# A change to a kernel

A Trainium2 kernel in raw Bass for eight cores. Each change is traced through the code before it is run; then its result is given, and at the end why.

## The inputs

From the reference program:

~~~python
kernel_name = 'mk_decoder_preln_d2_seqx_r4_160f4c'
~~~

The reference program's inputs, by name, type and shape, before any split over the cores:

~~~text
x: float32 [8, 256, 256]
ctx_768: float32 [8, 256, 192]
mask_BxS2_bk0: bool [8, 256]
L0_attn_in_proj_w: float32 [1024, 256]
L0_attn_conv_w: float32 [512, 4]
L0_attn_conv_b: float32 [512]
L0_attn_x_proj_w: float32 [96, 512]
L0_attn_dt_proj_w: float32 [512, 64]
L0_attn_dt_proj_b: float32 [512]
L0_attn_A_log: float32 [512, 16]
L0_attn_D: float32 [512]
L0_attn_conv_w_b: float32 [512, 4]
L0_attn_conv_b_b: float32 [512]
L0_attn_x_proj_w_b: float32 [96, 512]
L0_attn_dt_proj_w_b: float32 [512, 64]
L0_attn_dt_proj_b_b: float32 [512]
L0_attn_A_b_log: float32 [512, 16]
L0_attn_D_b: float32 [512]
L0_attn_out_proj_w: float32 [256, 512]
L0_xattn_ln1_g: float32 [256]
L0_xattn_ln1_b: float32 [256]
L0_xattn_ln2_g: float32 [192]
L0_xattn_ln2_b: float32 [192]
L0_xattn_Wq: float32 [256, 256]
L0_xattn_bq: float32 [256]
L0_xattn_Wk: float32 [192, 256]
L0_xattn_bk: float32 [256]
L0_xattn_Wv: float32 [192, 256]
L0_xattn_bv: float32 [256]
L0_xattn_Wo: float32 [256, 256]
L0_xattn_bo: float32 [256]
L0_ffn_weight: float32 [256, 256]
L1_attn_W_DQ: float32 [256, 32]
L1_attn_b_DQ: float32 [32]
L1_attn_W_UQ: float32 [32, 1024]
L1_attn_b_UQ: float32 [1024]
L1_attn_W_DKV: float32 [256, 32]
L1_attn_b_DKV: float32 [32]
L1_attn_W_UK: float32 [32, 1024]
L1_attn_b_UK: float32 [1024]
L1_attn_W_UV: float32 [32, 1024]
L1_attn_b_UV: float32 [1024]
L1_attn_W_QR: float32 [32, 256]
L1_attn_b_QR: float32 [256]
L1_attn_W_KR: float32 [256, 32]
L1_attn_b_KR: float32 [32]
L1_attn_W_O: float32 [1024, 256]
L1_attn_b_O: float32 [256]
L1_xattn_ln_x_g: float32 [192]
L1_xattn_ln_x_b: float32 [192]
L1_xattn_ln_l_g: float32 [256]
L1_xattn_ln_l_b: float32 [256]
L1_xattn_qn_g: float32 [64]
L1_xattn_kn_g: float32 [64]
L1_xattn_Wq: float32 [256, 256]
L1_xattn_Wkv: float32 [512, 192]
L1_xattn_Wlkv: float32 [512, 256]
L1_xattn_Wo: float32 [256, 256]
L1_xattn_bo: float32 [256]
L1_ffn_U1: float32 [256, 64]
L1_ffn_V1: float32 [64, 1024]
L1_ffn_b1: float32 [1024]
L1_ffn_U2: float32 [1024, 64]
L1_ffn_V2: float32 [64, 256]
L1_ffn_b2: float32 [256]
~~~

## The kernel

This version passes the check below. Parts that the changes do not touch are left out, as marked.

~~~python
from contextlib import ExitStack
import concourse.bass as bass
from concourse import mybir
F32 = mybir.dt.float32
U8 = mybir.dt.uint8
BF16 = mybir.dt.bfloat16
ALU = mybir.AluOpType
ACT = mybir.ActivationFunctionType
AX_X = mybir.AxisListType.X
P = 128
NCORES = 8
SEQ, DM = 256, 256
T = SEQ // P
EPS = 1e-5
BANK = 512
DIN, NSTATE, TAPS, RANK = 512, 16, 4, 64
# ... lines 17 to 24 left out
STEPS = 2 * NSTATE
# ... lines 26 to 30 left out
LAG = 3
D_STEPS = (2, 3, 5, 7)
DC = 192
CK = (P, DC - P)
# ... lines 35 to 56 left out
CONTEXT = (("lcols", (P, NLCOLS)), ("ctx", (P, T, DC)), ("wk0", (P, 2, E0)), ("wv0", (P, 2, E0)), ("wq0", (P, 2, E0)),
           ("wq0t", (P, 2, DM)), ("wo0", (P, 2, DM)), ("wkv1", (P, 2, 2 * DM)), ("out_w", (P, CH, DM)))
# ... lines 59 to 78 left out
def made_before(step, vector):
    return sum(by_vector(k) == vector for k in range(step))
def state_of(step):
    d = step // NSTATE
    place = made_before(step, by_vector(step)) - made_before(d * NSTATE, by_vector(step))
# ... lines 84 to 100 left out
SEMAPHORES = """vv x_in head_in in_x_in in_z_in proj_in_0 proj_in_1 context_in layers_in rows_in mask_in
# ... lines 102 to 106 left out
    decay_ready inject_pool inject_act injected scanned c_mm read_dve read_pool y_summed
    spare_mm spare_saved gate_ready gated gated_turned gated_act gated_dve k1c_mm k1c_saved v1c_saved k1c_turned k1c_t_saved outproj_mm
# ... lines 109 to 116 left out
def decoder_kernel(nc, dram):
    with ExitStack() as stack:
# ... lines 119 to 126 left out
        lcols, ctx_sb, wk0, wv0, wq0, wq0t, wo0, wkv1 = (w[n] for n in "lcols ctx wk0 wv0 wq0 wq0t wo0 wkv1".split())
# ... lines 128 to 137 left out
        ones = sb("ones", [P, P])
# ... lines 139 to 170 left out
        c1_t = sb("c1_t", [P, 2, SEQ])
        context_kv = carve(sb("context_kv", [P, 4 * SEQ]), (("k0_t", (P, 2, SEQ)), ("v0_t", (P, 2, SEQ))))
        after_diag = carve(xc_region, (("gq_t", (P, 2, SEQ)), ("vo", (P, T, DM))))
# ... lines 174 to 176 left out
        k0_t, v0_t, gq_t, vo = context_kv["k0_t"], context_kv["v0_t"], after_diag["gq_t"], after_diag["vo"]
# ... lines 178 to 191 left out
        scales = sb("scales", [P, 4])
# ... lines 193 to 222 left out
        CB, SPARE = BK[6], BK[7]
# ... lines 224 to 252 left out
        SPARE_JOBS = (("du_0", (4,)), ("du_1", (6,)), ("qb", (8,)), ("c_turn", (10,)), ("k0", (12, 12, 13, 14)),
                      ("v0", (16, 16, 17, 18)), ("gq", (20, 20, 21, 22)), ("kb", (24, 24)), ("vo", (26, 26, 27, 28)))
        JOBS = [*(name for name, _ in SPARE_JOBS), "ternary"]
        FILLED = {step: (name, steps) for name, steps in SPARE_JOBS for step in steps}
        EMPTIED = {min(steps[-1] + DBUF, STEPS - 1): name for name, steps in SPARE_JOBS}
        def job(name):
            return JOBS.index(name)
# ... lines 260 to 289 left out
        def _(pool):
            pool.memset(half_c[:, :], -0.5).then_inc(s["consts"], 1)
            pool.memset(ones[:, :], 1.0).then_inc(s["consts"], 1)
# ... lines 293 to 313 left out
            def inject_turned(step):
                d, n = step // NSTATE, state_of(step)
                if step == NSTATE:
                    pool.wait_ge(s["bt_saved"], 2)
                    pool.wait_ge(s["spare_saved"], job("du_1") + 1)
# ... lines 319 to 338 left out
            for step in range(STEPS):
                if step + 2 < STEPS and not by_scalar(step + 2):
# ... lines 341 to 352 left out
            pool.wait_ge(s["scanned"], counted(STEPS - 1))
            pool.tensor_tensor(buv_rep[:, :, :], ones[:, 0:LAT].unsqueeze(1).broadcast_to([P, NH, LAT]),
                               lcols[:, COLS["buv"][0]:COLS["buv"][0] + NH].unsqueeze(2).broadcast_to([P, NH, LAT]), ALU.mult).then_inc(s["w_lat"], 1)
            pool.wait_ge(s["injected"], counted(STEPS - 1))
# ... lines 357 to 359 left out
            pool.wait_ge(s["y_summed"], STEPS + 1)
# ... lines 361 to 375 left out
            pool.wait_ge(s["rows_in"], 16)
            add_bias(0, "bo0")
            pool.wait_ge(s["bias_folded"], 1)
            add_bias(2, "bo")
            for quad in (1, 2):
                pool.wait_ge(s["rinv"], quad + 1)
                for r in range(4):
                    p_row = pexp_of(quad)[:, r * SEQ:(r + 1) * SEQ]
                    pool.tensor_scalar(p_row, p_row, rinv[:, r % 2, 2 * quad + r // 2:2 * quad + r // 2 + 1], 1.0, ALU.mult, ALU.mult).then_inc(s["p_normed_pool"], 1)
            add_bias(3, "bo1")
            for head in range(H1):
                quad = PAIRS + head
                pool.wait_ge(s["rinv"], quad + 1)
                for t in range(T if head < H1 - 1 else 1):
                    p_row = pexp_of(quad)[:, t * 2 * SEQ:(t + 1) * 2 * SEQ]
                    pool.tensor_scalar(p_row, p_row, rinv[:, t, head:head + 1], 1.0, ALU.mult, ALU.mult).then_inc(s["p_normed_pool"], 1)
            inverse_root(4)
            add_bias(4, "b2")
        @block.scalar
        def _(act):
            act.preload_act_table_set("exp_and_others")
            act.wait_ge(s["head_in"], 16)
            act.activation(a_exp[:, :, :], cols[:, :, C_ALOG:NCOLS], ACT.Exp).then_inc(s["a_exped"], 1)
            act.wait_ge(s["m_turned"], 1)
            act.activation(norm_t[:, 0, :], BK[6][:, 0:SEQ], ACT.Copy).then_inc(s["norm_t_saved"], 1)
            act.preload_act_table(ACT.Silu)
            act.wait_ge(s["pads"], 2 * CH + 1)
            def conv_first(d, c):
                at = PAD * 2 if d else 0
                act.activation(xc[d][:, c, :], xpad[c][:, at:at + SEQ], ACT.Identity, bias=cols[:, d, C_CONVB + c:C_CONVB + c + 1],
                               scale=cols[:, d, C_CONVW + TAPS * c:C_CONVW + TAPS * c + 1]).then_inc(s["conv_first"], 1)
            def conv_silu(d, c):
                act.wait_ge(s["conv_sum"], d * CH + c + 1)
                act.activation(xc[d][:, c, :], xc[d][:, c, :], ACT.Silu).then_inc(s["xc_ready"], 1)
            def softplus(d, h):
                act.wait_ge(s["dt_mm"], 2 * d + h + 1)
                act.activation(half(delta[d], h), half(DT[d], h), ACT.Exp).then_inc(s["vv"],1); act.wait_ge(s["vv"],2*d+h+1); act.activation(half(delta[d], h), half(delta[d], h), ACT.Ln, bias=1.0).then_inc(s["delta_ready"], 1)
            for c in range(CH):
                act.wait_ge(s["inproj_mm"], c + 1)
                conv_first(0, c)
                conv_first(1, c)
            for c in range(CH):
                conv_silu(0, c)
            act.wait_ge(s["xproj_mm"], 1)
            act.activation(xdbl[0:XD, 0, :], BK[6][0:XD, 0:SEQ], ACT.Copy).then_inc(s["xdbl_saved"], 1)
            for c in range(CH):
                conv_silu(1, c)
            act.preload_act_table_set("natural_log_exp_and_others")
            for d in range(2):
                for h in range(2):
                    softplus(d, h)
            act.preload_act_table_set("exp_and_others")
            def copy(dst, src, **more):
                return act.activation(dst, src, ACT.Identity if more else ACT.Copy, **more)
            def copy_scaled(dst, src, scale):
                return act.activation(dst, src, ACT.Copy, scale=scale)
            def spare(name):
                act.wait_ge(s["spare_mm"], job(name) + 1)
                if name == "c_turn":
                    for dst, g, b in ((c0_t, "ln2_g", "ln2_b"), (c1_t, "lnx_g", "lnx_b")):
                        for c in range(2):
                            n = CK[c]
                            last = copy(dst[0:n, c, :], SPARE[0:n, c * SEQ:(c + 1) * SEQ], scale=col(g, c, n), bias=col(b, c, n))
                elif name in ("du_0", "du_1"):
                    h = ("du_0", "du_1").index(name)
                    last = copy(du_t[1][:, :, 2 * h * P:(2 * h + 2) * P], SPARE.rearrange("p (t e) -> p t e", t=T))
                elif name in ("k0", "v0"):
                    dst, bias = {"k0": (k0_t, "bk"), "v0": (v0_t, "bv")}[name]
                    for e in range(2):
                        last = copy(dst[:, e, :], SPARE[:, e * SEQ:(e + 1) * SEQ], bias=col(bias, e))
                elif name == "gq":
                    act.wait_ge(s["gq_scaled"], 1)
                    for c in range(2):
                        last = act.activation(gq_t[:, c, :], SPARE[:, c * SEQ:(c + 1) * SEQ], ACT.Copy, scale=g_sc[:, c:c + 1])
                elif name == "qb":
                    for e in range(2):
                        copy(qb[:, e:e + 1], SPARE[:, e:e + 1], bias=col("bq", e))
                    last = copy(bkv_twice[:, :], SPARE[:, 2:3])
                elif name == "kb":
                    last = act.activation(kb_row[:, :], SPARE[0:1, 0:SEQ], ACT.Copy, scale=sc_attn0)
# ... lines 456 to 462 stand in the diff
                if step >= INJ:
                    act.wait_ge(s["injected"], counted(step - INJ))
                if d:
                    act.wait_ge(s["spare_saved"], job("du_1") + 1)
                    act.wait_ge(s["bt_saved"], 2)
                else:
                    act.wait_ge(s["du_t_saved"], 2)
                for t in range(T):
                    last = copy_scaled(inject[:, step % INJ, :].rearrange("p (t e) -> p t e", t=T)[:, t, :], du_t[d][:, t, :], bt[:, d, t, n:n + 1])
                last.then_inc(s["inject_act"], 1)
            act.wait_ge(s["a_ready"], 1)
            for step in range(STEPS):
                d, n = divmod(step, NSTATE)
                if by_scalar(step):
                    inject_turned(step)
                lo, hi = (1, SEQ) if d == 0 else (0, SEQ - 1)
                if step in EMPTIED:
                    spare(EMPTIED[step])
                if step == 9:
                    act.wait_ge(s["c_shifted"], 1)
                    for t in range(T):
                        copy(c_norm[:, t, :], ctx_sb[:, t, :], scale=c_rstd[:, t:t + 1], bias=c_shift[:, t:t + 1]).then_inc(s["c_normed"], 1)
                if n < DBUF:
                    act.wait_ge(s["strip"], DBUF * d + n + 1)
                if step >= DBUF:
                    act.wait_ge(s["scanned"], counted(step - DBUF))
                for c in range(CH):
                    at = c * NSTATE + state_of(step)
                    if n == 0 and c % 2 == 0:
                        act.wait_ge(s["delta_ready"], 2 * d + c // 2 + 1)
                    last = act.activation(chunks(decay[step % DBUF])[:, c, lo:hi], chunks(delta[d])[:, c, lo:hi], ACT.Exp,
                                          scale=a_neg[:, d, at:at + 1])
                    if step == 0 and c % 2:
                        last.then_inc(s["decay_ready"], 1)
                if step:
                    last.then_inc(s["decay_ready"], 1)
            act.preload_act_table(ACT.Silu)
            act.wait_ge(s["z_saved"], 2)
            for h in range(2):
                act.activation(half(gate, h), half(gate, h), ACT.Silu).then_inc(s["gate_ready"], 1)
            act.preload_act_table_set("natural_log_exp_and_others")
            act.wait_ge(s["layers_in"], 16)
            act.activation(tern[:, 0, :], wf.rearrange("p c n -> p (c n)"), ACT.Abs, accum_out=scales[:, 0:1]).then_inc(s["abs_done"], 1)
            spare("ternary")
            act.wait_ge(s["gated_turned"], 1)
            copy(gated[:, 0, :, :].rearrange("p c k -> p (c k)"), half(D[2], 0)).then_inc(s["gated_act"], 1)
            def inverse_root(n, t):
                twice = n in (0, 3)
                act.wait_ge(s["moments"], T * n + t + 1)
                act.activation(var[:, t:t + 1], moments[:, t, 1:2], ACT.Ln, scale=1.0 + EPS if twice else 1.0,
                               bias=eps_c[:, 1:2] if twice else eps_c[:, 0:1]).then_inc(s["var"], 1)
                act.wait_ge(s["var"], T * n + t + 1)
                act.activation(rstd[:, t:t + 1], var[:, t:t + 1], ACT.Exp, scale=-0.5).then_inc(s["rstd"], 1)
            act.wait_ge(s["consts"], 4)
            for t in range(T):
                inverse_root(0, t)
            act.wait_ge(s["k1c_mm"], 1)
            copy(k1c[:, :, :].rearrange("p t d -> p (t d)"), SPARE)
            act.activation(c_sq[:, :], SPARE, ACT.Square).then_inc(s["k1c_saved"], 1)
            def turned(n, g=None, b=None):
                act.wait_ge(s["turned"], T * n + 1)
                if g is None:
                    act.activation(x_t[:, :, 0:P], BK[4][:, 0:2 * P].rearrange("p (c k) -> p c k", c=2), ACT.Copy).then_inc(s["turned_act"], 1)
                else:
                    act.activation(x_t[:, 0, 0:P], BK[4][:, 0:P], ACT.Identity, scale=col(g), bias=col(b))
                    act.activation(x_t[:, 1, 0:P], BK[4][:, P:2 * P], ACT.Identity, scale=col(g, 1), bias=col(b, 1)).then_inc(s["turned_act"], 1)
            def exps(quad, sp, n, keys):
                if quad >= PAIRS:
                    act.wait_ge(s["max_scaled"], quad - PAIRS + 1)
                if 2 <= quad < PAIRS + 2:
                    act.wait_ge(s["p_turned"], quad - 1)
                for r in range(n):
                    if quad < PAIRS:
                        act.wait_ge(s["neg_ready"], quad + 1)
                    c, h = (r % 2, 2 * quad + r // 2) if quad < PAIRS else (r, quad - PAIRS)
                    scale = 1.0 if quad < PAIRS else q_rms[:, c, h:h + 1]
                    act.activation(pexp_of(quad)[:, r * keys:(r + 1) * keys], sp[:, r * keys:(r + 1) * keys], ACT.Exp, scale=scale,
                                   bias=negm_of(quad)[:, r:r + 1], accum_out=rsum[:, c, h:h + 1]).then_inc(s["pexp"], 1)
            def heads_out(products, bank):
                act.wait_ge(s["pv_mm"], products)
# ... lines 543 to 551 left out
            act.wait_ge(s["k1c_mm"], 2)
            copy(v1[:, 0:2, :].rearrange("p t d -> p (t d)"), BK[4]).then_inc(s["v1c_saved"], 1)
# ... lines 554 to 556 left out
            copy(k1_t[:, :, 0:SEQ], SPARE.rearrange("p (c k) -> p c k", c=2)).then_inc(s["k1c_t_saved"], 1)
# ... lines 558 to 630 left out
        def _(pe):
            def rows_times(dst, src_t, weight, lo=0, n=DM, kp=(P, P)):
                for t in range(T):
                    for c in range(2):
                        last = pe.matmul(dst[:, t * n:(t + 1) * n], src_t[0:kp[c], c, t * P:(t + 1) * P], weight[0:kp[c], c, lo:lo + n],
                                         start=c == 0, stop=c == 1)
                return last
            def cols_times(dst, weight, src_t, kp=(P, P)):
                for e in range(2):
                    for c in range(2):
                        last = pe.matmul(dst[:, e * SEQ:(e + 1) * SEQ], weight[0:kp[c], c, e * P:(e + 1) * P], src_t[0:kp[c], c, :],
                                         start=c == 0, stop=c == 1)
                return last
            spin = ones[:, :].bitcast(BF16)
# ... lines 645 to 652 left out
                        last = pe.transpose(banks[c][0:n, at + t * P:at + (t + 1) * P], src[:, t, c * P:c * P + n], ident[:, :])
                return last
            pe.wait_ge(s["consts"], 2)
            keep_warm(22, BK[6])
            pe.wait_ge(s["head_in"], 16)
            for c in range(2):
                for t in range(T):
                    pe.wait_ge(s["m_normed"], t + 1)
                    last = pe.transpose(BK[6 + c][:, t * P:(t + 1) * P], m_norm[:, t, c * P:(c + 1) * P], ident[:, :])
                last.then_inc(s["m_turned"], 1)
            pe.wait_ge(s["in_x_in"], 16)
            pe.wait_ge(s["norm_t_saved"], 2)
            pe.wait_ge(s["pads"], 2 * CH + 1)
            for m in range(CH):
                if m == 2:
                    pe.wait_ge(s["conv_first"], 2)
                for c in range(2):
                    last = pe.matmul(xpad[m][:, PAD:PAD + SEQ], in_x[:, c, m * P:(m + 1) * P], norm_t[:, c, :], start=c == 0, stop=c == 1)
                last.then_inc(s["inproj_mm"], 1)
            for sums, n in ((1, 6), (2, 6), (3, 6)):
                pe.wait_ge(s["conv_sum"], sums)
                keep_warm(n, BK[6])
            def x_proj(d):
                if d:
                    pe.wait_ge(s["xdbl_saved"], d)
                for c in range(CH):
                    pe.wait_ge(s["xc_ready"], d * CH + c + 1)
                    last = pe.matmul(BK[6][0:XD, 0:SEQ], xp_w[:, d, c, :], xc[d][:, c, :], start=c == 0, stop=c == CH - 1)
                last.then_inc(s["xproj_mm"], 1)
            def dt_proj(dst, d, c):
                return pe.matmul(dst, dt_w[0:ONES_ROW + 1, d, c * P:(c + 1) * P], xdbl[0:ONES_ROW + 1, d, :], start=True, stop=True)
            def b_turned(d):
                pe.wait_ge(s["xdbl_saved"], d + 1)
                if d:
                    pe.wait_ge(s["bt_saved"], d)
                for t in range(T):
                    at = (d * T + t) * 2 * NSTATE
                    last = pe.transpose(SPARE[:, at:at + 2 * NSTATE], xdbl[RANK:RANK + 2 * NSTATE, d, t * P:(t + 1) * P],
                                        ident[RANK:RANK + 2 * NSTATE, RANK:RANK + 2 * NSTATE])
                last.then_inc(s["bt_mm"], 1)
            def dt_products(d):
                for h in range(2):
                    for c in range(2 * h, 2 * h + 2):
                        last = dt_proj(DT[d][:, c * SEQ:(c + 1) * SEQ], d, c)
                    last.then_inc(s["dt_mm"], 1)
            pe.wait_ge(s["proj_in_0"], 32)
            x_proj(0)
            pe.wait_ge(s["xdbl_saved"], 1)
            dt_products(0)
            b_turned(0)
            for sums in (5, 7):
                pe.wait_ge(s["conv_sum"], sums)
                keep_warm(4, BK[6])
            pe.wait_ge(s["proj_in_1"], 32)
            x_proj(1)
            pe.wait_ge(s["xdbl_saved"], 2)
            pe.wait_ge(s["conv_sum"], 2 * CH)
            dt_products(1)
            def spare_begins(name):
                k = job(name)
                if k:
                    pe.wait_ge(s["spare_saved"], k)
                if name == "qb":
                    pe.wait_ge(s["context_in"], 16)
                elif name == "c_turn":
                    pe.wait_ge(s["c_normed"], T)
                elif name in ("du_0", "du_1"):
                    pe.wait_ge(s["du_ready"], 2 + ("du_0", "du_1").index(name) + 1)
                elif name == "ternary":
                    pe.wait_ge(s["abs_done"], 1)
            def spare_whole(name):
                spare_begins(name)
                if name == "c_turn":
                    last = turn_rows((SPARE, SPARE), c_norm, DC)
                elif name in ("du_0", "du_1"):
                    last = du_turn(1, ("du_0", "du_1").index(name), SPARE)
                elif name == "qb":
                    for e in range(2):
                        for c in range(2):
                            pe.matmul(SPARE[:, e:e + 1], wq0[:, c, e * P:(e + 1) * P], col("ln1_b", c), start=c == 0, stop=c == 1)
# ... lines 733 to 739 stand in the diff
                dst = SPARE[:, a * SEQ:(a + 1) * SEQ]
                if name in ("k0", "v0"):
                    weight = {"k0": wk0, "v0": wv0}[name]
                    return pe.matmul(dst, weight[0:CK[c], c, a * P:(a + 1) * P], c0_t[0:CK[c], c, :], start=c == 0, stop=c == 1)
                if name == "gq":
                    return pe.matmul(dst, wq0t[:, c, a * P:(a + 1) * P], k0_t[:, c, :], start=c == 0, stop=c == 1)
                if name == "kb":
                    return pe.matmul(SPARE[0:1, 0:SEQ], qb[:, i:i + 1], k0_t[:, i, :], start=i == 0, stop=i == 1)
                return pe.matmul(dst, v0_t[:, c, a * P:(a + 1) * P], wo0[:, c, :], start=c == 0, stop=c == 1)
            def spare_with(step):
                name, steps = FILLED[step]
                if len(steps) == 1:
                    spare_whole(name)
                    return
                if step == steps[0]:
                    spare_begins(name)
                for i in range(len(steps)):
                    if steps[i] == step:
                        last = spare_product(name, i)
                if step == steps[-1]:
                    last.then_inc(s["spare_mm"], 1)
            def c_row(step):
                k = made_before(step, True)
                if k:
                    pe.wait_ge(s["read_dve"], k)
                at = RANK + NSTATE + state_of(step)
                pe.matmul(CB[:, 0:SEQ], ident[RANK:RANK + 2 * NSTATE, at:at + 1].broadcast_to([2 * NSTATE, P]),
                          xdbl[RANK:RANK + 2 * NSTATE, step // NSTATE, :], start=True, stop=True).then_inc(s["c_mm"], 1)
            def du_turn(d, h, bank):
                for t in range(T):
                    for i in range(2):
                        last = pe.transpose(bank[:, t * 2 * P + i * P:t * 2 * P + (i + 1) * P], chunks(du[d])[:, 2 * h + i, t * P:(t + 1) * P], ident[:, :])
                return last
            def injected(step, lo, hi):
                for c in range(lo, hi):
                    for t in range(T):
                        last = pe.transpose(INJECT[step % 2][:, c * SEQ + t * P:c * SEQ + (t + 1) * P],
                                            inject[:, step % INJ, t * DIN + c * P:t * DIN + (c + 1) * P], ident[:, :])
                last.then_inc(s["injected"], 1)
            def inject_step(step):
                if by_scalar(step):
                    pe.wait_ge(s["inject_act"], injected_by(step, True))
                else:
                    pe.wait_ge(s["inject_pool"], injected_by(step, False))
                if step == 1:
                    pe.wait_ge(s["delta_ready"], 4)
                else:
                    pe.wait_ge(s["scanned"], counted(step - 2))
                injected(step, 0, CH)
            def summed(step, t):
                for c in range(CH):
                    last = pe.matmul(half(Y, t)[:, c * P:(c + 1) * P], chunks(readout[:, step % RO, :])[:, c, t * P:(t + 1) * P], ident[:, :],
                                     start=False, stop=step == STEPS - 1, is_transpose=True, skip_group_check=True)
                return last
            def sum_step(step):
                if by_vector(step):
                    pe.wait_ge(s["read_dve"], made_before(step + 1, True))
                else:
                    pe.wait_ge(s["read_pool"], made_before(step + 1, False))
                for t in range(T):
                    last = summed(step, t)
                last.then_inc(s["y_summed"], 1)
            def z_product(t, c):
                last = pe.matmul(half(Y, t), norm_t[:, c, t * P:(t + 1) * P], in_z[:, c, :], start=c == 0, stop=c == 1)
                if c == 1:
                    last.then_inc(s["z_mm"], 1)
            pe.wait_ge(s["in_z_in"], 16)
            for h in range(2):
                pe.wait_ge(s["du_ready"], h + 1)
                du_turn(0, h, half(D[1], h)).then_inc(s["du_turned"], 1)
                if h == 0:
                    z_product(0, 0)
            z_product(0, 1)
            b_turned(1)
            for h in range(2):
                pe.wait_ge(s["inject_pool"], h + 1)
                pe.wait_ge(s["du_t_saved"], 2)
                injected(0, 2 * h, 2 * h + 2)
                z_product(1, h)
            def y_begins():
                pe.wait_ge(s["z_saved"], 2)
                for t in range(T):
                    pe.matmul(half(Y, t), spin[:, 0::2], spin.unsqueeze(1).broadcast_to([P, 2, SEQ]), start=True, stop=False, skip_group_check=True)
            def x_times_d(c):
                for t in range(T):
                    for d in range(2):
                        pe.matmul(half(Y, t)[:, c * P:(c + 1) * P], xc[d][:, c, t * P:(t + 1) * P], d_diag[:, d, c, :], start=False, stop=False, skip_group_check=True)
            for step in range(STEPS):
                if step + 1 < STEPS:
                    inject_step(step + 1)
                if by_vector(step):
                    c_row(step)
                if step == 2:
                    y_begins()
                    pe.wait_ge(s["diag_ready"], 2)
                if step >= LAG:
                    sum_step(step - LAG)
                if step in D_STEPS:
# ... lines 838 to 848 stand in the diff
                for c in range(CH):
                    last = pe.transpose(half(D[2], t)[:, c * P:(c + 1) * P], gated_t[:, t * DIN + c * P:t * DIN + (c + 1) * P], ident[:, :])
                last.then_inc(s["gated_turned"], 1)
            for t in range(T):
                if t == 0:
                    pe.wait_ge(s["gated_act"], 1)
                else:
                    pe.wait_ge(s["gated_dve"], 1)
                for c in range(CH):
                    last = pe.matmul(BK[2 + t][:, 0:DM], gated[:, t, c, :], out_w[:, c, :], start=c == 0, stop=c == CH - 1)
                last.then_inc(s["outproj_mm"], 1)
            def turn(n):
                for t in range(T):
                    pe.wait_ge(s["normed"], T * n + t + 1)
                    for c in range(2):
                        last = pe.transpose(BK[4 + t][:, c * P:(c + 1) * P], nrm[:, t, c * P:(c + 1) * P], ident[:, :])
                    last.then_inc(s["turned"], 1)
            def tile_turned(n, t):
                if t == 0:
# ... lines 868 to 875 stand in the diff
            for t in range(T):
                tile_turned(0, t)
                for c in range(2):
                    last = pe.matmul(BK[t][:, 0:SEQ], x_t[:, c, t * P:(t + 1) * P], gq_t[:, c, :], start=False, stop=c == 1,
                                     skip_group_check=True)
                last.then_inc(s["score0"], 1)
            def context_values(t):
                for c in range(2):
                    last = pe.matmul(BK[4][:, t * DM:(t + 1) * DM], c1_t[0:CK[c], c, t * P:(t + 1) * P], wkv1[0:CK[c], c, DM:2 * DM],
                                     start=c == 0, stop=c == 1)
                return last
            context_values(0)
            pe.wait_ge(s["k1c_saved"], 1)
            for c in range(T):
                pe.wait_ge(s["exp0"], c + 1)
                for k in range(2):
                    last = pe.transpose(BK[6 + k][:, c * P:(c + 1) * P],
                                        pe_[:, 0, c * SEQ + k * P:c * SEQ + (k + 1) * P], ident[:, :])
            last.then_inc(s["p0_turned"], 1)
            keep_warm(5, BK[2])
            pe.wait_ge(s["p0_act"], 1)
            pe.wait_ge(s["p0_dve"], 1)
            p0 = p_t[:, 0, 0:2 * SEQ].rearrange("p (k q) -> p k q", k=2)
            for t in range(T):
                for k in range(2):
                    last = pe.matmul(BK[2 + t][:, 0:DM], p0[:, k, t * P:(t + 1) * P], vo[:, k, :], start=k == 0, stop=k == 1)
                last.then_inc(s["out0_mm"], 1)
            context_values(1).then_inc(s["k1c_mm"], 1)
            pe.wait_ge(s["k1c_normed"], 1)
            turn_rows((SPARE, SPARE), k1c).then_inc(s["k1c_turned"], 1)
            pe.wait_ge(s["x_added"], 2 * T)
            for h in range(NH):
                at = h * (LAT + 1)
                last = pe.matmul(BK[2][QROW:QROW + LAT + 1, at:at + LAT + 1], uq_t[:, h, :], uk_t[:, h, :], start=True, stop=True)
            last.then_inc(s["fold_mm"], 1)
            pe.wait_ge(s["v1c_saved"], 1)
            turn(1)
            keep_warm(2, BK[3])
            pe.wait_ge(s["tern_ready"], 1)
            for t in range(T):
                tile_turned(1, t)
                for c in range(2):
                    last = pe.matmul(BK[t][:, 0:DM], x_t[:, c, t * P:(t + 1) * P], wf[:, c, :], start=c == 0, stop=c == 1)
                last.then_inc(s["ffn0_mm"], 1)
            for h in range(NH):
                at = h % 4 * LAT
                last = pe.matmul(BK[6][at:at + LAT, h // 4 * DM:(h // 4 + 1) * DM], uv_t[:, h, :], w_o[:, h, :], start=True, stop=True)
            last.then_inc(s["fold_mm"], 1)
            pe.wait_ge(s["w_lat"], 4)
            pe.wait_ge(s["k1c_t_saved"], 1)
            for h in range(NH):
                at = h % 4 * LAT
                last = pe.matmul(BK[7][at:at + LAT, 0:DM], buv_rep[:, h, :], w_o[:, h, :], start=h < 4, stop=h >= 4)
            last.then_inc(s["fold_mm"], 1)
            turn(2)
            keep_warm(3, BK[2])
            pe.wait_ge(s["x_added"], 3 * T)
            for t in range(T):
                tile_turned(2, t)
                for c in range(2):
                    last = pe.matmul(BK[3][QROW:QROW + LAT, t * P:(t + 1) * P], w_dq[:, c, :], x_t[:, c, t * P:(t + 1) * P], start=c == 0, stop=c == 1)
            last.then_inc(s["cq_mm"], 1)
            for t in range(T):
                for c in range(2):
                    last = pe.matmul(BK[1][:, t * P:(t + 1) * P], w_lat[:, c, :], x_t[:, c, t * P:(t + 1) * P], start=c == 0, stop=c == 1)
            last.then_inc(s["lat_mm"], 1)
            def head(q):
                if q >= 2:
                    pe.wait_ge(s["head_saved"], q - 1)
                pe.matmul(half(D[3], q % 2)[:, 0:SEQ], fold_pairs[:, 2 * q:2 * q + 2, :].rearrange("p h n -> p (h n)"), cq[:, :], start=True, stop=True).then_inc(s["head_mm"], 1)
            def score(q):
                if q >= 2:
                    pe.wait_ge(s["pexp"], 4 * (q - 1))
                pe.wait_ge(s["head_saved"], q + 1)
                for c in range(T):
                    for hh in range(2):
                        at, lo = (hh * 2 + c) * SEQ, hh * QROW
                        last = pe.matmul(D[q % 2][:, at:at + SEQ], qh[lo:lo + QROW, q, c * P:(c + 1) * P], kk[lo:lo + QROW, :], start=True, stop=True)
                        if c == T - 1:
                            last.then_inc(s["scored"], 1)
# ... lines 956 to 1010 left out
            pe.matmul(BK[3][:, DM:2 * DM], ones[:, :], bias_parts[:, :], start=True, stop=True).then_inc(s["fold_mm"], 1)
# ... lines 1012 to 1124 left out
        def _(dve):
# ... lines 1126 to 1167 left out
            def bt_saved(d):
                dve.wait_ge(s["bt_mm"], d + 1)
                dve.tensor_copy(bt[:, d, :, :].rearrange("p t n -> p (t n)"), SPARE[:, d * T * 2 * NSTATE:(d + 1) * T * 2 * NSTATE]).then_inc(s["bt_saved"], 1)
# ... lines 1171 to 1189 left out
            def scan(step):
# ... lines 1191 to 1198 left out
                if step >= HBUF:
                    before = step - HBUF
                    if by_vector(before):
                        dve.wait_ge(s["read_dve"], made_before(before + 1, True))
                    else:
                        dve.wait_ge(s["read_pool"], made_before(before + 1, False))
                scan_part(step, 0, W)
            def read_out(step):
                dve.wait_ge(s["scanned"], counted(step))
                dve.wait_ge(s["c_mm"], made_before(step + 1, True))
                if step >= RO:
                    dve.wait_ge(s["y_summed"], step - RO + 1)
                dve.tensor_tensor(chunks(readout[:, step % RO, :]), chunks(state[step % HBUF]),
                                  CB[:, 0:SEQ].unsqueeze(1).broadcast_to([P, CH, SEQ]), ALU.mult).then_inc(s["read_dve"], 1)
            for step in range(STEPS):
# ... lines 1214 to 1234 left out
            dve.wait_ge(s["scanned"], counted(STEPS - 1))
            dve.wait_ge(s["c_mm"], made_before(STEPS, True))
            dve.wait_ge(s["y_summed"], STEPS - RO)
            for t in range(T):
                k = STEPS - 1
                dve.tensor_tensor(chunks(readout[:, k % RO, :])[:, :, t * P:(t + 1) * P], chunks(state[k % HBUF])[:, :, t * P:(t + 1) * P],
                                  CB[:, t * P:(t + 1) * P].unsqueeze(1).broadcast_to([P, CH, P]), ALU.mult).then_inc(s["read_dve"], 1)
            dve.wait_ge(s["gate_ready"], 2)
            for t in range(T):
                dve.wait_ge(s["y_summed"], STEPS + t)
# ... lines 1245 to 1292 left out
            dve.wait_ge(s["spare_saved"], job("ternary") + 1)
            dve.tensor_scalar(scales[:, 1:2], scales[:, 1:2], 1.0 / (DM * DM), EPS, ALU.mult, ALU.max).then_inc(s["scale_step"], 1)
            dve.wait_ge(s["scale_step"], 1)
            dve.tensor_scalar(scales[:, 2:3], scales[:, 1:2], 0.5, None, ALU.mult).then_inc(s["scale_step"], 1)
            dve.tensor_scalar(scales[:, 3:4], scales[:, 1:2], -0.5, None, ALU.mult).then_inc(s["scale_step"], 1)
# ... lines 1298 to 1302 left out
            dve.tensor_scalar(tern[:, 1, :], flat, scales[:, 2:3], scales[:, 1:2], ALU.is_gt, ALU.mult).then_inc(s["tern_step"], 1)
            dve.tensor_scalar(tern[:, 2, :], flat, scales[:, 3:4], scales[:, 1:2], ALU.is_lt, ALU.mult).then_inc(s["tern_step"], 1)
# ... lines 1305 to 1439 left out
def layout(a):
# ... lines 1441 to 1468 left out
    parts = {
# ... lines 1470 to 1475 left out
        "wo0": two(f[x0 + "Wo"]), "wkv1": two(below(f[x1 + "Wkv"].T, 2 * P)), "out_w": two(f[m + "out_proj_w"].T),
# ... lines 1477 to 1513 left out
~~~

## The check

Each version is built for the chip and then run in the instruction-level simulator with its race detector on. The run must end, and the outputs must be finite and agree with the reference within bounds. A version can fail by a data race, a semaphore race, a deadlock, NaN or inf, wrong values, a read of memory that it has not written, or a refusal by the build. The simulator fills memory that was never written with NaN and refuses most reads of bytes that still belong to an earlier tile.

## Change 1, to the kernel above

~~~diff
--- before.py
+++ after.py
@@ -456,7 +456,7 @@
                 elif name == "vo":
                     last = copy(vo[:, :, :].rearrange("p t d -> p (t d)"), SPARE)
                 elif name == "ternary":
-                    last = copy(scales[:, 1:2], SPARE[:, 0:1])
+                    last = copy(scales[:, 1:2], CB[:, 0:1])
                 last.then_inc(s["spare_saved"], 1)
             def inject_turned(step):
                 d, n = step // NSTATE, state_of(step)
@@ -733,7 +733,7 @@
                     for hh in range(2):
                         last = pe.matmul(SPARE[hh * QROW:(hh + 1) * QROW, 2:3], ident[:, 0:QROW], col("bkv"), start=True, stop=True)
                 elif name == "ternary":
-                    last = pe.matmul(SPARE[:, 0:1], ones[:, :], scales[:, 0:1], start=True, stop=True)
+                    last = pe.matmul(CB[:, 0:1], ones[:, :], scales[:, 0:1], start=True, stop=True)
                 last.then_inc(s["spare_mm"], 1)
             def spare_product(name, i):
                 a, c = divmod(i, 2)
@@ -838,11 +838,18 @@
                     x_times_d(D_STEPS.index(step))
                 if step in FILLED:
                     spare_with(step)
-            for step in range(STEPS - LAG, STEPS - 1):
-                sum_step(step)
+            def context_keys(t):
+                for c in range(2):
+                    last = pe.matmul(SPARE[:, t * DM:(t + 1) * DM], c1_t[0:CK[c], c, t * P:(t + 1) * P], wkv1[0:CK[c], c, 0:DM], start=c == 0, stop=c == 1)
+                return last
+            sum_step(STEPS - 3)
+            pe.wait_ge(s["spare_saved"], job("vo") + 1)
+            context_keys(0)
+            sum_step(STEPS - 2)
             for t in range(T):
                 pe.wait_ge(s["read_dve"], made_before(STEPS, True) + t)
                 summed(STEPS - 1, t).then_inc(s["y_summed"], 1)
+            pe.wait_ge(s["read_dve"], made_before(STEPS, True) + T)
             spare_whole("ternary")
             for t in range(T):
                 pe.wait_ge(s["gated"], t + 1)
@@ -868,8 +875,7 @@
                     pe.wait_ge(s["turned_act"], n + 1)
                 else:
                     pe.wait_ge(s["turned_dve"], n + 1)
-            pe.wait_ge(s["spare_saved"], len(JOBS))
-            rows_times(SPARE, c1_t, wkv1, kp=CK).then_inc(s["k1c_mm"], 1)
+            context_keys(1).then_inc(s["k1c_mm"], 1)
             turn(0)
             for t in range(T):
                 pe.matmul(BK[t][:, 0:SEQ], ones[0:1, :], kb_row[:, :], start=True, stop=False, skip_group_check=True)
~~~

### Trace

1. The diff, hunk by hunk.
- ACT `spare("ternary")`: the source moves from `SPARE[:, 0:1]` (BK[7]) to `CB[:, 0:1]` (BK[6]); the destination `scales[:, 1:2]` stays.
- PE `spare_whole("ternary")`: the product's destination moves from SPARE to CB, column 0.
- PE after the step loop: `context_keys(t)` is new and writes SPARE columns 0:256 or 256:512. The loop over steps 29 and 30 becomes `sum_step(STEPS - 3)`, a wait `spare_saved >= job("vo") + 1`, `context_keys(0)`, `sum_step(STEPS - 2)`. After the two last `summed` calls a wait `read_dve >= made_before(STEPS, True) + T` is added.
- PE before `turn(0)`: the wait `spare_saved >= len(JOBS)` and the full `rows_times(SPARE, ...)` go; `context_keys(1)` takes their place and increments k1c_mm.

2. Is the count of y_summed kept? With STEPS = 32 and LAG = 3, the step loop sums steps 0 to 28, giving 29. `sum_step(29)` and `sum_step(30)` give 31, and the two `summed(31, t)` calls give 32 and 33. DVE waits for `STEPS + t` = 32, 33 and Pool for `STEPS + 1` = 33. The old loop `range(29, 31)` covered the same two steps, so this closes.

3. Can the new wait on spare_saved stall? JOBS is du_0, du_1, qb, c_turn, k0, v0, gq, kb, vo, ternary, so `job("vo") + 1` is 9. ACT gives the ninth increment in its step loop at `min(28 + DBUF, STEPS - 1)`, at most step 31, and calls `spare` there before that step's wait on `scanned`. If step 31 is by scalar, `inject_turned` comes first and needs `injected` of an earlier step; PE has issued injections through 31 during its own step 30. The vo products were issued by PE at steps 26 to 28 and carry spare_mm. Nothing ACT needs up to there comes from PE work after `sum_step(29)`. The wait can be met.

4. Are the operands of `context_keys(0)` written? `c1_t` is written by ACT in `c_turn`, whose increment is the fourth of spare_saved; the wait for 9 covers it. Its rows 0:128 and 0:64 match `CK = (128, 64)`, and the matmul reads `c1_t[0:CK[c], ...]`. `wkv1` belongs to CONTEXT, and PE has waited for context_in at qb; the DMA lines are left out. Columns 0:DM of wkv1 are the key half, as `rows_times` with lo=0, n=256 took them.

5. Does splitting the SPARE product damage its accumulation? For t=0, c=0 starts and c=1 adds, in columns 0:256. For t=1, c=0 has start again. The Trainium skill's PSUM page says that such a first matmul clears written-bits over the whole bank and quadrants, not data. The t=0 sums are complete by then and nothing adds to them later, so they survive. Between the two calls PE writes `half(Y, t)`, CB, `half(D[2], t)`, BK[2] and BK[3]; ternary no longer touches SPARE. ACT reads SPARE only after k1c_mm, which the last t=1 product increments, and matmuls complete in order. The removed wait on the ternary save protected SPARE column 0, which no longer holds that value. Closed.

6. Who still reads CB when ternary overwrites it? DVE reads CB in `read_out` and in the final two half reads of step 31, each with `.then_inc(s["read_dve"], 1)`. PE waits for them through read_dve before the ternary matmul. ACT's own read of CB follows `spare_mm >= 10`. The matmul is 128 by 1 with ones as the stationary operand, legal for PSUM. The ordering against DVE depends on the value of the waits, counted next.

7. How far does read_dve rise? Let M = `made_before(32, True)`, the number of steps k in 0..31 with by_vector(k). Step 31 is a vector step: the final block reads CB for `k = STEPS - 1` after waiting for `c_mm >= M`, and `c_row` runs only for vector steps. So vector steps before 31 number M - 1. `read_out` gives one increment per such step; this agrees with `sum_step`, which waits for `made_before(step + 1, True)`, and with `c_row`, which waits for `made_before(step, True)`. Before the final block the semaphore is therefore M - 1.

8. The final block, by hand: t=0 raises it to M, t=1 raises it to M + 1. PE's loop waits for `M + 0` before `summed(31, 0)` and `M + 1` before `summed(31, 1)`, which is an exact match with those two increments. The added wait asks for `M + T` = M + 2. That needs one increment more than T half reads supply.

9. Could another line supply it? An extra increment before the final block would let the exact waits of step 8 pass before their data was read out. After the block, the printed DVE lines wait for gate_ready and y_summed; lines 1245 to 1292 are left out, but the name read_dve is tied to readouts, and no readout remains after step 31. No printed line gives a further increment.

10. What follows on the other engines? PE stops before `spare_whole("ternary")`, so spare_mm stays at 9. ACT blocks in `spare("ternary")` on 10. DVE and Pool can finish the y work, since y_summed reached 33, but `gated_turned` is never incremented and DVE later waits for `spare_saved >= 10`. Every engine ends up waiting behind PE, and no output is completed.

11. Weighing: the SPARE split, the early vo wait and the CB reuse hold up. The bound M + 2 against a maximum of M + 1 is met on every schedule, before any value could be judged. The forecast is a hang on PE at the added read_dve wait.

Verdict before the run: it deadlocks (chance of passing: 4 in 100).

### Result

The version deadlocked.

~~~text
DeadlockException: Deadlock detected!
simulate(): machine quiescent with 18 timeline(s) still parked — deadlock:
  core 0 I-1633: parked on SemWait { wait: SyncWait { sync_type: semaphore, id: 153, ant_name: Some("read_dve"), wait_mode: sem_ge_imm, wait_value: Some(10), wait_reg: None }, receive_overhead_ns: 12 }
  core 0 I-2373: parked on SemWait { wait: SyncWait { sync_type: semaphore, id: 160, ant_name: Some("gated_turned"), wait_mode: sem_ge_imm, wait_value: Some(2), wait_reg: None }, receive_overhead_ns: 7 }
  core 0 I-257: parked on SemWait { wait: SyncWait { sync_type: semaphore, id: 176, ant_name: Some("c_ms"), wait_mode: sem_ge_imm, wait_value: Some(1), wait_reg: None }, receive_overhead_ns: 35 }
[cut]
~~~

## Trying a fix

Steps 8 and 9 found this fault. The parked wait on read_dve for 10 is M + T with M = 8 and T = 2, while the supply ends at 9. gated_turned for 2 waits behind it; the message is cut. The bound must be M + T - 1.

~~~diff
--- before.py
+++ after.py
@@ -850,5 +850,5 @@
                 pe.wait_ge(s["read_dve"], made_before(STEPS, True) + t)
                 summed(STEPS - 1, t).then_inc(s["y_summed"], 1)
-            pe.wait_ge(s["read_dve"], made_before(STEPS, True) + T)
+            pe.wait_ge(s["read_dve"], made_before(STEPS, True) + T - 1)
             spare_whole("ternary")
             for t in range(T):
~~~

The second half read of step 31 raises read_dve to 9, so the wait passes exactly when the last reader of CB is done. The new risk is the removed wait for the ternary save: PE later transposes into BK[6]. It first waits for gated_act, which ACT increments after that save, so the order holds. Left-out users of BK[6] remain a small risk. Chance of passing: 90 in 100.

The patched version passed the check.

The run confirms that 9 is reached and that the rest of the change passes in the simulator; the patched version was not run on a chip. The patch cures the fault and gives up nothing. The corrected line adds no order, since the loop's t = 1 turn already waits for the same count on PE. No run tested the SPARE split, the early vo wait or the CB reuse alone.

## Why change 1 failed

A wait above the total of all increments is never met; the rule comes from the code's own count. Before the change the ternary product went to SPARE, so the half reads of CB needed no wait ahead of it. With the product in CB, the loop's t = 1 wait gives that order. A chip would hang too: the Trainium skill's page on debugging hangs names an unsatisfiable semaphore wait as a cause.

The trace in hindsight. The forecast was right, and by the real cause. Step 8 decided it, on the count of step 7.

Step 9 rested partly on left-out DVE lines; the parked wait settles that none of them that DVE could reach gives a further increment. The pass of the patched version bears out steps 3 to 6 for the simulator, taken together: the vo wait is met, the split SPARE product keeps its values, and the ternary product in CB is ordered.

To carry over. When a wait is added after a loop that already waits with `+ t`, add up every increment of that semaphore and compare the total with the new bound: `+ T` is one above the last `+ t`, and where no increment follows the T of the loop, it is met only if the semaphore already stands at the base before the first of them.
